# Top-p threshold search, first attention step: one ScalarE sum over all four tiles, masks placed ahead of the next block's refinement

A Trainium2 kernel in raw Bass, reviewed for correctness before it was run.

## The reference

~~~python
import numpy as np
import jax
import jax.numpy as jnp
def _softmax(x, axis=-1):
    return jax.nn.softmax(x, axis=axis)
def _gelu(x):
    return jax.nn.gelu(x, approximate=True)
def _silu(x):
    return jax.nn.silu(x)
def _sigmoid(x):
    return jax.nn.sigmoid(x)
def _layernorm(x, axis=-1, eps=1e-05):
    m = jnp.mean(x, axis=axis, keepdims=True)
    v = jnp.var(x, axis=axis, keepdims=True)
    return (x - m) / jnp.sqrt(v + eps)
def _scatter_add(tgt, idx, src, axis=0):
    return tgt.at[idx].add(src)
def _segment_sum(src, seg, n):
    return jax.ops.segment_sum(src, seg, n)
kernel_name = 'mk_adj_preln_d4_adj_r2_0abb9e'
def setup_inputs(seed: int=0):
    np.random.seed(seed)
    _w = jnp.asarray
    def _rec_inputs():
        import jax
        import jax.numpy as jnp
        _gk = jax.random.key(seed)
        x = -0.0005207 + 1.001 * jax.random.normal(jax.random.fold_in(_gk, 1), (2048, 128), jnp.float32)
        _w = (1.0 + jnp.arange(2048, dtype=jnp.float32)) ** (-0.5)
        _w = _w / _w.mean()
        _pij = jnp.clip(0.00390625 * _w[:, None] * _w[None, :], 0.0, 1.0)
        _a = jax.random.uniform(jax.random.fold_in(_gk, 2), (2048, 2048)) < _pij
        _a = jnp.logical_or(_a, jnp.eye(2048, dtype=bool))
        _af = _a.astype(jnp.float32)
        _af = _af * jax.random.uniform(jax.random.fold_in(_gk, 3), (2048, 2048), jnp.float32, 0.05, 1)
        adj = _af
        return (x, adj)
    x, adj = _rec_inputs()
    def _L0_gnn_setup():
        import jax, jax.numpy as jnp
        import numpy as np
        import math
        N = 4096
        FIN = 128
        FOUT = 128
        key = jax.random.key(seed)
        k1, k2, k3, k4 = jax.random.split(key, 4)
        x = jax.random.normal(k1, (N, FIN), dtype=jnp.float32)
        adj = jax.random.uniform(k2, (N, N), dtype=jnp.float32)
        stdv = 1.0 / math.sqrt(FOUT)
        W = jax.random.uniform(k3, (FIN, FOUT), minval=-stdv, maxval=stdv, dtype=jnp.float32)
        b = jax.random.uniform(k4, (FOUT,), minval=-stdv, maxval=stdv, dtype=jnp.float32)
        return {'input': x, 'adj': adj, 'W': W, 'b': b}
    _L0_gnn_all = _L0_gnn_setup()
    _L0_gnn_in = {k: v for k, v in _L0_gnn_all.items() if k in ('W', 'b')}
    del _L0_gnn_all
    def _L1_gnn_setup():
        import jax, jax.numpy as jnp
        import numpy as np
        D_IN = 128
        D_ATTN = 64
        STEPS = 2
        TOP_P = 0.9
        TAU = 1.0
        LN_EPS = 1e-05
        N_NODES = 4096
        def _top_p_attention(X, W1, W2, W3):
            q = X @ W1.T @ W2.T
            k = X @ W3.T
            logits = q @ k.T / TAU
            probs = jax.nn.softmax(logits, axis=-1)
            idx = jnp.argsort(-probs, axis=-1)
            sp = jnp.take_along_axis(probs, idx, axis=-1)
            cs = jnp.cumsum(sp, axis=-1)
            keep_sorted = cs - sp < TOP_P
            rows = jnp.arange(probs.shape[0])[:, None]
            mask = jnp.zeros(probs.shape, dtype=bool).at[rows, idx].set(keep_sorted)
            A = probs * mask
            return A / jnp.maximum(A.sum(-1, keepdims=True), 1e-12)
        key = jax.random.key(seed)
        ks = jax.random.split(key, 8)
        N, d, da, steps = (N_NODES, D_IN, D_ATTN, STEPS)
        X = jax.random.normal(ks[0], (N, d), dtype=jnp.float32)
        S = jax.random.uniform(ks[1], (N, N), dtype=jnp.float32)
        W1 = jax.random.normal(ks[2], (da, d), dtype=jnp.float32) / np.sqrt(d)
        W2 = jax.random.normal(ks[3], (da, da), dtype=jnp.float32) / np.sqrt(da)
        W3 = jax.random.normal(ks[4], (da, d), dtype=jnp.float32) / np.sqrt(d)
        U1 = jax.random.normal(ks[5], (steps, d, d), dtype=jnp.float32) / np.sqrt(d)
        U2 = jax.random.normal(ks[6], (steps, d, d), dtype=jnp.float32) / np.sqrt(d)
        ln_g = jnp.ones((d,), dtype=jnp.float32)
        ln_b = jnp.zeros((d,), dtype=jnp.float32)
        return {'X': X, 'S': S, 'W1': W1, 'W2': W2, 'W3': W3, 'U1': U1, 'U2': U2, 'ln_g': ln_g, 'ln_b': ln_b}
    _L1_gnn_all = _L1_gnn_setup()
    _L1_gnn_in = {k: v for k, v in _L1_gnn_all.items() if k in ('W1', 'W2', 'W3', 'U1', 'U2', 'ln_g', 'ln_b')}
    del _L1_gnn_all
    def _L2_gnn_setup():
        import jax, jax.numpy as jnp
        import numpy as np
        N = 4096
        E = 4096
        C = 128
        ALPHA = 0.1
        BETA = 0.5
        key = jax.random.key(seed)
        k1, k2, k3 = jax.random.split(key, 3)
        x_0 = jax.random.normal(k1, (N, C), dtype=jnp.float32)
        mask = (jax.random.uniform(k2, (N, E)) < 0.004).astype(jnp.float32)
        idx = jnp.arange(N)
        incidence_1 = mask.at[idx, idx].set(1.0)
        W = jax.random.normal(k3, (C, C), dtype=jnp.float32) / jnp.sqrt(C)
        return {'x_0': x_0, 'incidence_1': incidence_1, 'W': W}
    _L2_gnn_all = _L2_gnn_setup()
    _L2_gnn_in = {k: v for k, v in _L2_gnn_all.items() if k in ('W',)}
    del _L2_gnn_all
    def _L3_gnn_setup():
        import jax, jax.numpy as jnp
        import numpy as np
        MIN_NORM = 1e-15
        BALL_EPS = 1e-05
        C_IN = 1.0
        C_OUT = 1.0
        def _artanh(x):
            x = jnp.clip(x, -1.0 + 1e-07, 1.0 - 1e-07)
            return 0.5 * (jnp.log1p(x) - jnp.log1p(-x))
        def _norm(x):
            return jnp.maximum(jnp.linalg.norm(x, axis=-1, keepdims=True), MIN_NORM)
        def proj(x, c):
            norm = _norm(x)
            maxnorm = (1.0 - BALL_EPS) / jnp.sqrt(c)
            return jnp.where(norm > maxnorm, x / norm * maxnorm, x)
        def expmap0(u, c):
            sc = jnp.sqrt(c)
            un = _norm(u)
            return jnp.tanh(sc * un) * u / (sc * un)
        def logmap0(p, c):
            sc = jnp.sqrt(c)
            pn = _norm(p)
            return _artanh(sc * pn) * p / (sc * pn)
        def mobius_matvec(m, x, c):
            sc = jnp.sqrt(c)
            xn = _norm(x)
            mx = x @ m.T
            mxn = _norm(mx)
            res = jnp.tanh(mxn / xn * _artanh(sc * xn)) * mx / (mxn * sc)
            zero_row = jnp.all(mx == 0, axis=-1, keepdims=True)
            return jnp.where(zero_row, jnp.zeros((), dtype=res.dtype), res)
        def mobius_add(x, y, c):
            x2 = jnp.sum(x * x, axis=-1, keepdims=True)
            y2 = jnp.sum(y * y, axis=-1, keepdims=True)
            xy = jnp.sum(x * y, axis=-1, keepdims=True)
            num = (1.0 + 2.0 * c * xy + c * y2) * x + (1.0 - c * x2) * y
            denom = 1.0 + 2.0 * c * xy + c * c * x2 * y2
            return num / jnp.maximum(denom, MIN_NORM)
        key = jax.random.key(seed)
        k1, k2, k3, k4 = jax.random.split(key, 4)
        N, D_IN, D_OUT = (4096, 128, 128)
        x = proj(0.05 * jax.random.normal(k1, (N, D_IN), dtype=jnp.float32), C_IN)
        adj = jax.random.uniform(k2, (N, N), dtype=jnp.float32)
        adj = adj / jnp.sum(adj, axis=1, keepdims=True)
        bound = np.sqrt(2.0) * np.sqrt(6.0 / (D_IN + D_OUT))
        weight = jax.random.uniform(k3, (D_OUT, D_IN), dtype=jnp.float32, minval=-bound, maxval=bound)
        bias = 0.01 * jax.random.normal(k4, (D_OUT,), dtype=jnp.float32)
        return {'x': x, 'adj': adj, 'weight': weight, 'bias': bias}
    _L3_gnn_all = _L3_gnn_setup()
    _L3_gnn_in = {k: v for k, v in _L3_gnn_all.items() if k in ('weight', 'bias')}
    del _L3_gnn_all
    return {'x': x, 'adj': adj, 'L0_gnn_W': _L0_gnn_in['W'], 'L0_gnn_b': _L0_gnn_in['b'], 'L1_gnn_W1': _L1_gnn_in['W1'], 'L1_gnn_W2': _L1_gnn_in['W2'], 'L1_gnn_W3': _L1_gnn_in['W3'], 'L1_gnn_U1': _L1_gnn_in['U1'], 'L1_gnn_U2': _L1_gnn_in['U2'], 'L1_gnn_ln_g': _L1_gnn_in['ln_g'], 'L1_gnn_ln_b': _L1_gnn_in['ln_b'], 'L2_gnn_W': _L2_gnn_in['W'], 'L3_gnn_weight': _L3_gnn_in['weight'], 'L3_gnn_bias': _L3_gnn_in['bias']}
def reference(x, adj, L0_gnn_W, L0_gnn_b, L1_gnn_W1, L1_gnn_W2, L1_gnn_W3, L1_gnn_U1, L1_gnn_U2, L1_gnn_ln_g, L1_gnn_ln_b, L2_gnn_W, L3_gnn_weight, L3_gnn_bias):
    import jax
    import jax.numpy as jnp
    def _L0_gnn_ref(input, adj, W, b):
        import jax, jax.numpy as jnp
        import numpy as np
        import math
        N = 4096
        FIN = 128
        FOUT = 128
        A = adj + jnp.eye(adj.shape[0], dtype=adj.dtype)
        D = 1.0 / jnp.sqrt(jnp.sum(A, axis=1))
        A = A * D[:, None] * D[None, :]
        support = input @ W
        out = A @ support
        return jax.nn.relu(out + b)
    def _L1_gnn_ref(X, S, W1, W2, W3, U1, U2, ln_g, ln_b):
        import jax, jax.numpy as jnp
        import numpy as np
        D_IN = 128
        D_ATTN = 64
        STEPS = 2
        TOP_P = 0.9
        TAU = 1.0
        LN_EPS = 1e-05
        N_NODES = 4096
        def _top_p_attention(X, W1, W2, W3):
            q = X @ W1.T @ W2.T
            k = X @ W3.T
            logits = q @ k.T / TAU
            probs = jax.nn.softmax(logits, axis=-1)
            idx = jnp.argsort(-probs, axis=-1)
            sp = jnp.take_along_axis(probs, idx, axis=-1)
            cs = jnp.cumsum(sp, axis=-1)
            keep_sorted = cs - sp < TOP_P
            rows = jnp.arange(probs.shape[0])[:, None]
            mask = jnp.zeros(probs.shape, dtype=bool).at[rows, idx].set(keep_sorted)
            A = probs * mask
            return A / jnp.maximum(A.sum(-1, keepdims=True), 1e-12)
        N = X.shape[0]
        R = S + jnp.eye(N, dtype=X.dtype)
        R = R / R.sum(-1, keepdims=True)
        Z = jnp.zeros_like(X)
        Xf = X
        Xa = X
        for n in range(STEPS):
            A = _top_p_attention(Xa, W1, W2, W3)
            Xf = R @ Xf
            Xa = A @ Xa
            Z = Z + Xf @ U1[n].T + Xa @ U2[n].T
        h = X + Z
        mu = h.mean(-1, keepdims=True)
        var = jnp.mean((h - mu) ** 2, axis=-1, keepdims=True)
        return (h - mu) / jnp.sqrt(var + LN_EPS) * ln_g + ln_b
    def _L2_gnn_ref(x_0, incidence_1, W):
        import jax, jax.numpy as jnp
        import numpy as np
        N = 4096
        E = 4096
        C = 128
        ALPHA = 0.1
        BETA = 0.5
        m_0_1 = incidence_1.T @ x_0
        node_degree = jnp.sum(incidence_1, axis=1)
        edge_degree = node_degree @ incidence_1 / jnp.sum(incidence_1, axis=0)
        m_1_0 = incidence_1 @ (m_0_1 / jnp.sqrt(edge_degree)[:, None]) / jnp.sqrt(node_degree)[:, None]
        x_combined = (1.0 - ALPHA) * m_1_0 + ALPHA * x_0
        return (1.0 - BETA) * x_combined + BETA * (x_combined @ W.T)
    def _L3_gnn_ref(x, adj, weight, bias):
        import jax, jax.numpy as jnp
        import numpy as np
        MIN_NORM = 1e-15
        BALL_EPS = 1e-05
        C_IN = 1.0
        C_OUT = 1.0
        def _artanh(x):
            x = jnp.clip(x, -1.0 + 1e-07, 1.0 - 1e-07)
            return 0.5 * (jnp.log1p(x) - jnp.log1p(-x))
        def _norm(x):
            return jnp.maximum(jnp.linalg.norm(x, axis=-1, keepdims=True), MIN_NORM)
        def proj(x, c):
            norm = _norm(x)
            maxnorm = (1.0 - BALL_EPS) / jnp.sqrt(c)
            return jnp.where(norm > maxnorm, x / norm * maxnorm, x)
        def expmap0(u, c):
            sc = jnp.sqrt(c)
            un = _norm(u)
            return jnp.tanh(sc * un) * u / (sc * un)
        def logmap0(p, c):
            sc = jnp.sqrt(c)
            pn = _norm(p)
            return _artanh(sc * pn) * p / (sc * pn)
        def mobius_matvec(m, x, c):
            sc = jnp.sqrt(c)
            xn = _norm(x)
            mx = x @ m.T
            mxn = _norm(mx)
            res = jnp.tanh(mxn / xn * _artanh(sc * xn)) * mx / (mxn * sc)
            zero_row = jnp.all(mx == 0, axis=-1, keepdims=True)
            return jnp.where(zero_row, jnp.zeros((), dtype=res.dtype), res)
        def mobius_add(x, y, c):
            x2 = jnp.sum(x * x, axis=-1, keepdims=True)
            y2 = jnp.sum(y * y, axis=-1, keepdims=True)
            xy = jnp.sum(x * y, axis=-1, keepdims=True)
            num = (1.0 + 2.0 * c * xy + c * y2) * x + (1.0 - c * x2) * y
            denom = 1.0 + 2.0 * c * xy + c * c * x2 * y2
            return num / jnp.maximum(denom, MIN_NORM)
        h = proj(mobius_matvec(weight, x, C_IN), C_IN)
        hyp_bias = proj(expmap0(bias[None, :], C_IN), C_IN)
        h = proj(mobius_add(h, hyp_bias, C_IN), C_IN)
        x_tangent = logmap0(h, C_IN)
        support_t = adj @ x_tangent
        h = proj(expmap0(support_t, C_IN), C_IN)
        xt = jax.nn.relu(logmap0(h, C_IN))
        return proj(expmap0(xt, C_OUT), C_OUT)
    h = jnp.maximum(_layernorm(x, axis=-1), 0.0)
    x = x + _L0_gnn_ref(h, adj, L0_gnn_W, L0_gnn_b)
    h = jnp.maximum(_layernorm(x, axis=-1), 0.0)
    x = x + _L1_gnn_ref(h, adj, L1_gnn_W1, L1_gnn_W2, L1_gnn_W3, L1_gnn_U1, L1_gnn_U2, L1_gnn_ln_g, L1_gnn_ln_b)
    h = jnp.maximum(_layernorm(x, axis=-1), 0.0)
    x = x + _L2_gnn_ref(h, adj, L2_gnn_W)
    h = jnp.maximum(_layernorm(x, axis=-1), 0.0)
    x = x + _L3_gnn_ref(h, adj, L3_gnn_weight, L3_gnn_bias)
    return x
_drawn_inputs = setup_inputs
def setup_inputs(seed=0):
    import zlib
    import numpy as np
    out = dict(_drawn_inputs(seed))
    spreads = {'L1_gnn_ln_g': (1.0, 0.2), 'L1_gnn_ln_b': (0.0, 0.1)}
    factors = {}
    for name, (base, spread) in spreads.items():
        noise = np.random.default_rng([zlib.crc32(name.encode()), seed]).standard_normal(out[name].shape)
        drawn = base * np.exp(spread * noise) if base else spread * noise
        out[name] = jnp.asarray(drawn.astype(out[name].dtype))
    for name, factor in factors.items():
        out[name] = (out[name] * factor).astype(out[name].dtype)
    return out
~~~

## The kernel before

This version passed the check below.

Parts that the change does not touch are left out, as marked.

~~~python
from contextlib import ExitStack, contextmanager
import numpy as np
import concourse.bass as bass
from concourse import mybir
ALU = mybir.AluOpType
ACT = mybir.ActivationFunctionType
AX = mybir.AxisListType
F32 = mybir.dt.float32
I32 = mybir.dt.int32
U8 = mybir.dt.uint8
P = 128
N = 2048
NT = N // P
DA = 64
BK = 512
G = BK // P
NB = NT // G
STEPS = 2
TOP_P = 0.9
LN_EPS = 1e-5
CLIP0 = 0.02
Z90 = 1.2816
D90 = 0.1755
BEND = 8.0
REACH = 1.2
REACH_HI = 1.99
SOFT = (40.0, 20.0)
SUMS = (2, 3)
AHEAD = (10.0, 7.0)
ROUNDING = 2e-5
LEAN = 0.2
UNIT = 2 * P
UNITS = N // UNIT
UNITS_IN = (6, 2, 0, 0, 6, 2, 0, 0)
HALF = NT // 2
ABOVE = 1.0001
TOP = 8
TIE = 8
UNSURE = 4
WINDOW = 32
SETS = 8
MAXNORM = float(np.float32(1.0 - 1e-5))
CLIP = float(np.float32(1.0 - 1e-7))
ATANH_MAXNORM = 0.5 * float(np.log((1.0 + MAXNORM) / (1.0 - MAXNORM)))
TINY = 1e-15
W1T, W3T, W2T, U1T, U2T, L2WT, L3WT = 0, 1, 2, 3, 5, 7, 8
B0, LNG, LNB, B3 = 0, 1, 2, 3
class Steps:
# ... lines 49 to 61 left out
    @contextmanager
    def loop(self, i, trips, each):
        at = self.base + self.n
        self.base, self.n = at + i * each, 0
        yield
        assert self.n == each, (self.n, each)
        self.base, self.n = at + trips * each, 0
def over(ap, shape):
    return ap.unsqueeze(2).to_broadcast(shape)
def gnn_kernel(nc, x, adj, W0, b0, W1, W2, W3, U1, U2, ln_g, ln_b, L2W, L3W, b3, out):
# ... lines 72 to 74 left out
    keep_x1 = nc.dram_tensor("keep_x1", [N, P], F32).ap().rearrange("(t p) c -> p t c", p=P)
    keep_at = nc.dram_tensor("keep_at", [UNITS * P, NT * UNIT], F32).ap()\
        .rearrange("(u p) (j c) -> p u j c", p=P, c=UNIT)
    deg_dram = nc.dram_tensor("keep_degrees", [NT, P], F32).ap()
    with ExitStack() as ctx:
        def sb(name, shape, dt=F32):
            return ctx.enter_context(nc.sbuf_tensor(name, shape, dt))
        def sem(name):
            return ctx.enter_context(nc.semaphore(name))
        AT = sb("AT", [P, UNITS, NT, UNIT])
        row = AT[:, :, :, :].rearrange("p u j c -> p (u j c)").rearrange("p (r n) -> p r n", n=N)
        EA = sb("EA", [P, G, N])
        EB = row[:, 0:G, :]
        K = sb("K", [P, NT, P])
        hr = sb("hr", [P, NT, P])
        R = sb("R", [P, NT, P])
        XT = sb("XT", [P, N])
        XR = XT[:, :].rearrange("p (t c) -> p t c", c=P)
        keys = K[:, :, :].rearrange("p t c -> p (t c)")
        ST = [sb(f"ST{i}", [P, BK]) for i in range(2)]
        T = sb("T", [P, G, P])
        WT = sb("WT", [P, 9, P])
        BC = sb("BC", [P, 4, P])
# ... lines 98 to 108 left out
        L, LS = [lists[:, m * G * WINDOW:(m + 1) * G * WINDOW].rearrange("p (k e) -> p k e", k=G) for m in range(2)]
        CUT, MK = [row[:, 9, m * BK + BK // 2:m * BK + BK // 2 + G * (WINDOW - 1)].rearrange("p (k e) -> p k e", k=G)
                   for m in (1, 2)]
        V, CU = [lists[:, BK // 2 + m * G * TOP:BK // 2 + (m + 1) * G * TOP].rearrange("p (k e) -> p k e", k=G)
# ... lines 113 to 118 left out
        M = EA[:, 2, :].rearrange("p (t c) -> p t c", c=P)
        xs = EA[:, 1, 0:BK]
        hs = EA[:, 1, BK:2 * BK]
        U = EA[:, 0, :].rearrange("p (t c) -> p t c", c=P)
        rs = sb("rs", [P, NT])
# ... lines 124 to 134 left out
        Z = sb("Z", [P, 2, G])
# ... lines 136 to 164 left out
        kept_pos = [U[:, G * (q + 1):G * (q + 2), :] for q in range(2)]
        hy = EA[:, 1, 2 * BK:2 * BK + 12 * NT].rearrange("p (m t) -> p m t", t=NT)
        sqj = EA[:, 3, 0:BK].rearrange("p (k c) -> p k c", c=P)
        hm = EA[:, 1, 2 * BK + 12 * NT:2 * BK + 13 * NT].bitcast(I32)
        PS = ctx.enter_context(nc.psum_tensor("PS", [P, 8, BK], F32))
        def bank(b):
# ... lines 171 to 175 left out
        names = """in_x in_small ident_ok expo_ok wt_t wt_ok nat_sum nat_act at_t at_out pw_in pw_out h_ready h_t h_st
# ... lines 177 to 181 left out
            sure_steps ksum_ok mean_mm mean_ok lnz_ok gap_ok guess_steps guess_ok
            cs_ok at_saved un_half un_st un_t un_row un_pr un_z th_ok sum_ok roots_ok fin_sq bias_ok h2_t h2_st hw_mm x2_ok mask_ok
            ln_steps ln_sq ln_var ln_pow ln_root ln_y ln_t ln_ts ln_x ln_x2 h2_act diag_ok early_in x2_dma"""
        (in_x, in_small, ident_ok, expo_ok, wt_t, wt_ok, nat_sum, nat_act, at_t, at_out, pw_in, pw_out,
# ... lines 186 to 191 left out
         ksum_ok, mean_mm, mean_ok, lnz_ok, gap_ok, guess_steps, guess_ok,
         cs_ok, at_saved, un_half, un_st, un_t, un_row, un_pr, un_z, th_ok, sum_ok, roots_ok, fin_sq, bias_ok, h2_t, h2_st, hw_mm, x2_ok, mask_ok,
         ln_steps, ln_sq, ln_var, ln_pow, ln_root, ln_y, ln_t, ln_ts, ln_x, ln_x2, h2_act, diag_ok, early_in, x2_dma) = [sem(n) for n in names.split()]
        slab_in = [sem(f"slab_in{i}") for i in range(2)]
# ... lines 196 to 206 left out
        BOTH = (0, NB)
        MEANS = P
        LN_ROOTS = 3 * NB + 8
        AHEAD_BLOCKS = NB - 1
        RING = G * AHEAD_BLOCKS
        LN_ORDER = ((0, 0), (0, 1), (1, 0), (1, 1), (2, 0), (2, 1))
        ORDER = (2, 3, 1, 0)
        FRONT = (NT // 2, NT)
        REAR = (0, NT // 2)
        FINAL = (4, 5, 0, 3)
        ring = [row[:, r, :] for r in (14, 15, 11)]
        IN_EA = range(2 * G - 1, RING - 1)
        def natural(t):
            if t in IN_EA:
                return EA[:, t - IN_EA[0], :]
            return ring[t % 3] if t < RING else EB[:, t % G, :]
        def natural_in(t):
            if t in IN_EA:
                return nat_in[t - IN_EA[0]], 16 * (NB + 1)
            return (nat_ring[t % 3], 16 * (t // 3 + 1 if t < IN_EA[0] else 3)) if t < RING else (nat_eb[t % G], 16)
        def turned_at(b, h):
            return bank(4 + h)[:, 0:2 * P] if b == 2 else bank(7)[:, 2 * P:4 * P]
        def summed_at(b, h):
            return bank(6 + h)[:, 0:2 * P] if b == 2 else bank(7)[:, 2 * P:4 * P]
        x1_first = hr[:, G:2 * G, :]
        x2_first = hr[:, 2 * G:3 * G, :]
        early_g, early_b = hr[:, 3 * G, :], hr[:, 3 * G + 1, :]
        def normed_at(b, second):
            return LN_ORDER.index((b, second)) + 1
        def summed_by_act(t):
            return t % (2 * G) == 2 * G - 1
        def row_sum_done(t):
            by_act = sum(summed_by_act(s) for s in range(t + 1))
            return (nat_act, by_act) if summed_by_act(t) else (nat_sum, t + 1 - by_act)
        def half(gi, k):
            return 4 * (k % 2) if gi in BOTH else 0
        def sums_by(gi, m=0):
            step, g = gi // NB, gi % NB
            before = sum(2 * (SUMS[s] + 2 * (G - 1) * (NB - 1)) for s in range(step))
            return before + (2 * m if g == 0 else 2 * SUMS[step] + 2 * (G - 1) * (2 * (g - 1) + m))
        def thresholds_by(gi, m=0):
            step, g = gi // NB, gi % NB
            before = sum(SUMS[s] + 2 * (NB - 1) for s in range(step))
            return before + (m if g == 0 else SUMS[step] + 2 * (g - 1) + m)
        block = ctx.enter_context(nc.Block())
        raw = hr
        small = [(W0s, W0), (BC[:, B0, :], b0.unsqueeze(0).to_broadcast([P, P])), (raw[0:DA, 0, :], W1),
                 (raw[0:DA, 1, :], W3), (raw[0:DA, 2, 0:DA], W2), (raw[:, 3, :], U1[0]), (raw[:, 4, :], U1[1]),
                 (raw[:, 5, :], U2[0]), (raw[:, 6, :], U2[1]), (raw[:, 7, :], L2W), (raw[:, 8, :], L3W)]
        def blk_tiles(i):
            return bass.ds(i * G, G)
        @block.sync
        def _(sp):
            for s in range(G):
                sp.dma_start(EA[:, s, :], adj_tiles[:, s, :]).then_inc(nat_in[s], 16)
                if s == 0:
                    sp.dma_start(K[:, :, :], x_rows).then_inc(in_x, 16)
            for t in range(G, NT):
                done, count = row_sum_done(t - G)
                sp.wait_ge(at_t, 4 * (t - G + 1))
                sp.wait_ge(done, count)
                sp.dma_start(EA[:, t % G, :], adj_tiles[:, t, :]).then_inc(nat_in[t % G], 16)
            sp.wait_ge(deg_s, 1)
            sp.dma_start(deg_dram, ST[1][0:NT, 0:P]).then_inc(deg_d1, 16)
            sp.wait_ge(deg_d1, 16)
            sp.wait_ge(at_t, 4 * NT)
            sp.dma_start(EA[:, 3, :], deg_dram.rearrange("t p -> (t p)").unsqueeze(0).to_broadcast([P, N]))\
              .then_inc(deg_d2, 16)
            sp.wait_ge(at_out, 4 * NT + 4)
# ... lines 276 to 313 left out
            for t in IN_EA:
                natural_load(t)
            sp.wait_ge(sum_ok, sums_by(2 * NB - 1, 1) + 2 * (G - 1))
            for n, src in ((1, ln_g), (2, ln_b), (3, b3)):
                sp.dma_start(BC[:, n, :], src.unsqueeze(0).to_broadcast([P, P])).then_inc(bc_dma, 16)
# ... lines 319 to 421 left out
        def _(pe):
# ... lines 423 to 427 left out
            with pe.Fori(0, NB) as i:
                for s in range(G):
                    t = i * G + s
                    pe.wait_ge(nat_in[s], 16 * (i + 1))
                    for b in range(4):
                        pe.wait_ge(at_out, 4 * t + b + 1)
                        for k in range(4):
                            j = 4 * b + k
                            tr = turn(bank(4 + b)[:, k * P:(k + 1) * P], EA[:, s, j * P:(j + 1) * P])
                        tr.then_inc(at_t, 1)
                    if s == 2:
# ... lines 439 to 443 left out
                    if s == 3:
# ... lines 445 to 447 left out
                        for k in range(4):
                            mm = pe.matmul(bank(1)[:, k * P:(k + 1) * P], ST[0][:, k * P:(k + 1) * P], W0s,
                                           start=True, stop=True)
                        mm.then_inc(s_mm, 1)
            pe.wait_ge(at_out, 4 * NT + 4)
# ... lines 453 to 469 left out
            def unit_sums(u):
# ... lines 471 to 473 left out
                if u > 0:
                    pe.wait_ge(un_st, u)
                    pe.wait_ge(un_row, min(u, UNITS))
                left = hr if p == 0 else Xf
                for j in range(NT):
                    if j % HALF == 0:
                        pe.wait_ge(slab_in[j // HALF], 16 * (u + 1))
                    mm = pe.matmul(bank(6)[:, 2 * P:4 * P], left[:, j, :], slab[:, j, :],
                                   start=(j == 0), stop=(j == NT - 1))
                    if j == HALF - 1:
                        mm.then_inc(un_half, 1)
                    if j == 0:
                        for k in range(2):
                            pe.matmul(bank(6)[:, (2 + k) * P:(3 + k) * P], left[:, 2 * c + k, :], ident[:, :],
                                      start=False, stop=False)
                mm.then_inc(un_half, 1)
            def unit_rows(u):
# ... lines 491 to 499 left out
                for k in range(2):
                    mm = pe.matmul(bank(7)[:, (2 + k) * P:(3 + k) * P], st[:, k * P:(k + 1) * P], WT[:, U1T + p, :],
                                   start=True, stop=True)
                mm.then_inc(un_pr, 1)
            pe.wait_ge(wt_ok, 8)
# ... lines 505 to 513 left out
            def keys_of(n):
                pe.wait_ge(h_st, 1 + NB + n + 1)
                pe.matmul(bank(n), WT[:, W3T, :], XT[:, n * BK:(n + 1) * BK],
                          start=True, stop=True).then_inc(k_mm, 1)
            def first_query():
                pe.matmul(bank(7)[0:DA, :], WT[:, W1T, 0:DA], XT[:, 0:BK], start=True, stop=True).then_inc(t1_mm, 1)
            def second_query():
                pe.wait_ge(t1_out, 1)
                pe.matmul(bank(7), WT[0:DA, W2T, :], ST[0][0:DA, :], start=True, stop=True)\
                  .then_inc(q_mm, 1)
            MEANWHILE = {3: lambda: first_rows(2), 4: lambda: hr_turned(0), 5: lambda: hr_turned(1),
# ... lines 525 to 577 left out
            def logits(step, g, k):
# ... lines 579 to 590 left out
                mm.then_inc(logits_ok, 1)
            def unit(step, g, u, early=False):
                pe.wait_ge(mean_ok, NB * step + (2 if early else min(g + 3, NB)))
                if step + g > 0:
# ... lines 595 to 708 left out
            def later_keys(n):
                pe.wait_ge(exT_ok, G * (n + 1))
                pe.matmul(bank(n), WT[:, W3T, :], xaT[:, n * BK:(n + 1) * BK],
                          start=True, stop=True).then_inc(k_mm, 1)
            for step in range(STEPS):
                if step == 0:
# ... lines 715 to 838 left out
            PARTS = {1: 0, 11: 1, 14: 2}
# ... lines 840 to 871 left out
            for b in range(NB):
                for j in range(*REAR):
                    if b == 0:
                        pe.wait_ge(y_ok, 3 * NB - (0 if j < G else 1))
                    mm = pe.matmul(halves(FINAL[b]), XR[:, j, :], AT[:, 2 * b:2 * b + 2, j, :],
                                   start=False, stop=(j == REAR[1] - 1))
                    if b > 0 and j == 3:
                        last_rows(b - 1)
# ... lines 880 to 882 left out
        def _(act):
# ... lines 884 to 893 left out
            for i in range(NB):
                for s in range(G):
                    t = i * G + s
                    if summed_by_act(t):
                        done, count = row_sum_done(t)
                        act.wait_ge(nat_in[s], 16 * (i + 1))
                        if count > 1:
                            act.wait_ge(done, count - 1)
                        act.activation(row_junk, EA[:, s, :], ACT.Copy, accum_out=nd[:, t:t + 1]).then_inc(done, 1)
                    for b in range(4):
                        act.wait_ge(at_t, 4 * t + b + 1)
# ... lines 905 to 926 left out
            def column_sums(j0, j1):
                for j in range(j0, j1):
                    if j > 1:
                        act.wait_ge(sums, j - 1)
                    act.activation(EA[:, j % 2, :].rearrange("p (u c) -> p u c", c=UNIT), AT[:, :, j, :], ACT.Copy,
                                   accum_out=cs[:, j:j + 1]).then_inc(sums, 1)
            def first_out(b):
# ... lines 934 to 944 left out
            SUMS_BY = (0, 6, 11, 16)
# ... lines 946 to 994 left out
            def exponential(step, g, k):
                gi = NB * step + g
                E = EA if g % 2 == 0 else EB
# ... lines 998 to 1019 left out
            def sums_below(step, g, m, tiles):
                gi = NB * step + g
                E = EA if g % 2 == 0 else EB
                th = guesses[g % 2][:, 0, :]
                n = sums_by(gi, m)
                act.wait_ge(th_ok, thresholds_by(gi, m) + 1)
                n += 2 * tiles[0] if g > 0 else 0
                for k in tiles:
                    for f, func in enumerate((ACT.Relu, ACT.Sign)):
                        if n > 1:
                            act.wait_ge(sum_ok, n - 1)
                        act.activation(act_junk[f], E[:, k, :], func, scale=-1.0, bias=th[:, k:k + 1],
                                       accum_out=below[:, f, k:k + 1]).then_inc(sum_ok, 1)
                        n += 1
            def attend(step, g, k, between=None, normed=None, inside=None):
                gi = NB * step + g
                def result_out(k):
# ... lines 1037 to 1039 left out
                    copy(dst, bank(7)[:, 0:P]).then_inc(exT_ok, 1)
                    if normed is not None and k < 2:
                        turned_out(normed, k)
                    act.wait_ge(z_mm, c + 1)
# ... lines 1044 to 1046 left out
                    else:
                        act.activation(R[:, t, :], bank(7)[:, P:2 * P], ACT.Copy, accum_out=rs[:, t:t + 1])\
                           .then_inc(z_ok, 1)
                    if normed is not None and k in (1, 2):
                        summed_out(normed, k - 1)
                c = G * gi + k
# ... lines 1053 to 1118 left out
            for step in range(STEPS):
# ... lines 1120 to 1124 left out
                queries(step, 1)
                sums_below(step, 0, 0, (3,))
                u = sum(UNITS_IN[:NB * step])
                for g in range(NB):
                    last = sum(UNITS_IN[:NB * step + g + 1])
                    more = g < NB - 1
                    def unit_next():
# ... lines 1132 to 1135 left out
                    if more:
                        exponential(step, g + 1, 0)
                        if g == 0:
                            sums_below(step, 0, 1, (3,))
                    elif step == 0:
                        keys_of(1, 0)
                        keys_of(1, 1)
                        queries(1, 0)
                    normed = g - 2 if step == 1 and g > 1 else None
                    if normed is not None:
                        first_scaled(normed)
                    for k in range(G):
                        if g > 0:
                            attend(step, g - 1, k, (lambda: guess(step, g + 1)) if more and k == G - 1 else None, normed,
                                   inside=(lambda: exponential(step, g + 1, 1)) if more and k == 0 else None)
                        if g == 0 and k == 1 and SUMS[step] > 2:
                            sums_below(step, 0, 2, (3,))
                        if g == 0 and k > 0:
                            exponential(step, 1, k)
                        if g > 0 and more and 0 < k < G - 1:
                            exponential(step, g + 1, k + 1)
                        if g == 0:
                            if k == G - 1:
                                guess(step, 1)
                            unit_next()
                    if g < NB - 2:
                        queries(step, g + 2)
                    if more:
                        if normed == 0:
                            second_norm(0)
                            sums_below(step, g + 1, 0, (0,))
                            second_scaled(0)
                            sums_below(step, g + 1, 0, (1, 2))
                        else:
                            sums_below(step, g + 1, 0, (0, 1, 2))
                        unit_next()
                        if step == 1 and g > 0:
                            first_norm(g - 1)
                        sums_below(step, g + 1, 1, (0, 1))
                        unit_next()
                        sums_below(step, g + 1, 1, (2,))
                    while u < last:
                        unit_next()
                if step == 0:
                    keys_of(1, 2)
                else:
                    second_norm(1)
                    first_norm(2)
                    second_scaled(1)
                    first_scaled(2)
                    turned_out(2, 0)
                    turned_out(2, 1)
                    summed_out(2, 0)
                    summed_out(2, 1)
                    second_norm(2)
                    second_scaled(2)
                for k in range(G):
                    attend(step, NB - 1, k)
            for b in range(NB):
                act.wait_ge(h2_t, b + 1)
                copy(XT[:, b * BK:(b + 1) * BK], bank(4 + b)).then_inc(h2_st, 1)
            for n in range(NB):
                act.wait_ge(m_mm, NT)
                if n > 1:
                    act.wait_ge(m_t, n - 1)
# ... lines 1201 to 1257 left out
        def _(dve):
            v = Steps(dve, dve_steps)
            GP = [P, G, P]
            def tt(o, x0, x1, op):
                return dve.tensor_tensor(o, x0, x1, op)
            def ts(o, x0, s1, op1, s2=None, op2=None):
                return dve.tensor_scalar(o, x0, s1, s2, op1, op2) if op2 is not None else \
                    dve.tensor_scalar(o, x0, s1, None, op1)
            def stt(o, x0, s, op0, x1, op1, **k):
# ... lines 1267 to 1288 left out
            for i in range(NB):
                for s in range(G):
                    t = i * G + s
                    if not summed_by_act(t):
                        dve.wait_ge(nat_in[s], 16 * (i + 1))
                        total(nd[:, t:t + 1], EA[:, s, :]).then_inc(nat_sum, 1)
                    if s == 0:
                        dve.wait_ge(h_t, 1 + i)
# ... lines 1297 to 1324 left out
            dve.wait_ge(at_out, 4 * NT + 4)
            sq_mid = EA[:, 2, 0:BK].rearrange("p (k c) -> p k c", c=P)
            junk0 = EA[:, 2, BK:2 * BK].bitcast(U8).rearrange("p (u c) -> p u c", c=UNIT)
            degrees = EA[:, 3, :].rearrange("p (u c) -> p u c", c=UNIT)
            last_junk = T[:, :, :].rearrange("p k c -> p (k c)").bitcast(U8).rearrange("p (u c) -> p u c", c=UNIT)
            def edges(j0, j1):
                for j in range(j0, j1):
                    v(stt(junk0 if j < NT - 1 else last_junk, AT[:, :, j, :], 1.0, ALU.mult, degrees, ALU.mult, accum_out=es[:, j:j + 1]))
            EDGES_BY = (4, 7, 10, 12, 13)
# ... lines 1334 to 1376 left out
            guess_of = [Guess(rows_) for rows_ in guesses]
            def row_max(gi, k, odd=0):
                par, b = gi % 2, half(gi, odd)
                dve.wait_ge(logits_ok, G * gi + k + 1)
                v(dve.tensor_reduce(mxv[:, odd:odd + 1], PS[:, b:b + 4, :], AX.XY, ALU.max))
                ts(negmax[:, par, bass.ds(k, 1)], mxv[:, odd:odd + 1], -1.0, ALU.mult).then_inc(negmax_ok, 1)
            def row_maxima(gi):
                for k in range(G):
                    row_max(gi, k, k % 2)
                    if k == 0:
                        logit_mean(gi)
# ... lines 1388 to 1439 left out
            class Dyn:
                def __init__(self, sm_, reg, each):
                    self.sem, self.reg, self.each = sm_, reg, each
                    self.at, self.n = dve.snap(reg), 0
                def put(self, ins):
# ... lines 1445 to 1454 left out
                def end(self):
                    assert self.n == self.each, (self.n, self.each)
                    dve.reg_add(self.reg, self.reg, self.each)
            def any_row(w):
                w(dve.transpose(ft[:, :], fl[:, :]))
# ... lines 1460 to 1498 left out
                w(tt(s_(2), s_(2), s_(4), ALU.mult))
                w(tt(new[:, 1:5:3, :], twice(s_(2)), twice(br[:, 1, :]), ALU.add))
                w(tt(new[:, 0:6:5, :], new[:, 1:5:3, :], new[:, 1:5:3, :], ALU.mult))
            def more_rounds(E, gi, window):
                load_more()
                with dve.While(lambda: dve.snap(more[0])):
                    w = Dyn(round_steps, rounds, 38)
                    a_round(E, w, gi, window, [clip[:, 0:1], clip[:, 1:2]])
                    w.put(tt(s_(5), hi, lo, ALU.subtract))
                    w(ts(clip[:, 0:1], clip[:, 0:1], 1.25, ALU.mult, 0.5, ALU.min))
                    w.put(stt(s_(2), s_(5), 0.5, ALU.mult, lo, ALU.add))
                    w(ts(bi[:, :], clip[:, 0:1], 0.5, ALU.is_ge))
                    w.put(ts(clip[:, 1:2], clip[:, 0:1], -1.0, ALU.mult, 1.0, ALU.add))
                    w(dve.copy_predicated(new[:, 0:6:5, :], bi[:, :].unsqueeze(1).to_broadcast([P, 2, G]),
                                          twice(s_(2))))
                    unfinished(w, window)
                    w.end()
                    load_more()
            def mass_above(E, gi, k):
                v.put(stt(junks[k], E[:, k, :], guess_of[gi % 2].th[:, k:k + 1], ALU.is_ge, E[:, k, :],
                          ALU.mult, accum_out=Fv[:, k:k + 1]))
            def surplus(q):
                v(tt(q.fval, Fv[:, :], q.Tt, ALU.subtract))
            def surplus_below(q, gi, m):
                dve.wait_ge(sum_ok, sums_by(gi, m) + 2 * (1 if gi in BOTH else G - 1))
                v.put(stt(pa, below[:, 1, :], float(N), ALU.add, q.th, ALU.mult))
                v(tt(pb, below[:, 0, :], q.spare, ALU.add))
                v(stt(q.fval, pa, -0.5, ALU.mult, pb, ALU.add))
            def last_tile(q, gi):
                mass_above(EA if gi % 2 == 0 else EB, gi, G - 1)
                v.wait()
            def last_surplus(q):
                v(tt(q.fval[:, G - 1:G], Fv[:, G - 1:G], q.Tt[:, G - 1:G], ALU.subtract))
            def bounded(q):
                v(tt(is_neg[:, :], q.fval, q.margin, ALU.is_lt))
                v.put(dve.copy_predicated(q.th_neg, is_neg[:, :], q.th))
            def stepped(q, reach, least=-REACH):
                v(ts(q.step_u, q.step_u, reach, ALU.min, least, ALU.max))
                v.put(ts(pa, q.step_u, 2.0, ALU.add))
                v(ts(pb, q.step_u, -1.0, ALU.mult, 2.0, ALU.add))
                v.put(tt(pa, pa, q.th, ALU.mult))
                v(dve.reciprocal(pb, pb))
                v(tt(q.th, pa, pb, ALU.mult))
                v(tt(q.th, q.th, q.th_neg, ALU.min))
            def first_step(q):
                v.put(tt(pa, q.fval, q.rZ, ALU.mult))
                bounded(q)
                v.put(tt(q.step_u, q.fval, q.inv_slope, ALU.mult))
                v(ts(pa, pa, 1.0, ALU.add))
                v(dve.reciprocal(pa, pa))
                v(tt(q.step_u, q.step_u, pa, ALU.mult))
                stepped(q, REACH)
            def remember(q, m, step):
                v.put(ts(soft, q.th, SOFT[m], ALU.mult))
                v.put(stt(num, q.step_u, -1.0, ALU.mult, q.step_u, ALU.max))
                v.put(dve.tensor_copy(f_old, q.fval))
                if m == SUMS[step] - 2:
                    v.put(ts(ahead, q.th, AHEAD[step], ALU.mult))
            def weigh(q):
                v.put(tt(pa, soft, q.inv_slope, ALU.mult))
            def weighed():
                v.put(tt(num, num, pa, ALU.add))
            def next_step(q, last):
                v.put(tt(den, q.fval, f_old, ALU.subtract))
                bounded(q)
# ... lines 1564 to 1575 left out
            def shared_surplus(q, gi, m):
                surplus_below(q, gi, m)
                v(tt(q.fval[:, 0:G - 1], Fv[:, 0:G - 1], q.Tt[:, 0:G - 1], ALU.subtract))
            def third_sum(E, gi, between):
                q = guess_of[gi % 2]
                mass_above(E, gi, 0)
                remember(q, 1, gi // NB)
                if gi not in BOTH:
                    between()
                mass_above(E, gi, 1)
                v.wait(1)
                weigh(q)
                mass_above(E, gi, 2)
                v.wait(1)
                weighed()
                if gi in BOTH:
                    between()
                if gi in BOTH:
                    v.wait()
                    shared_surplus(q, gi, 2)
                else:
                    mass_above(E, gi, 3)
                    v.wait()
                    surplus(q)
                next_step(q, True)
            def first_sums(E, gi, between):
                q = guess_of[gi % 2]
                for k in range(G - 1):
                    mass_above(E, gi, k)
                v.wait()
                shared_surplus(q, gi, 0)
                first_step(q)
                dve.sem_inc(th_ok, 1)
                between()
                mass_above(E, gi, 0)
                remember(q, 0, gi // NB)
                mass_above(E, gi, 1)
                v.wait(1)
                weigh(q)
                mass_above(E, gi, 2)
                v.wait(1)
                weighed()
                v.wait()
                shared_surplus(q, gi, 1)
                next_step(q, SUMS[gi // NB] == 2)
                if SUMS[gi // NB] > 2:
                    dve.sem_inc(th_ok, 1)
            def under(w, E, bound, k, **kw):
# ... lines 1624 to 1698 left out
            def group(E, gi, left):
                q = guess_of[gi % 2]
                nq = guess_of[1 - gi % 2]
                def next_max(k):
                    if left > 0:
                        row_max(gi + 1, k, k % 2)
                if gi in BOTH:
                    def early():
                        logit_mean(gi + 1)
                        next_max(0)
                    first_sums(E, gi, early)
                if SUMS[gi // NB] > 2:
                    third_sum(E, gi, lambda: next_max(1))
                else:
                    next_max(1)
                for k in range(G):
                    if gi > 0:
                        dve.wait_ge(e_turned, 4 * (G * (gi - 1) + k + 1))
                    if gi not in BOTH and k == 0:
                        next_max(2)
                    under(v, E, q.th, k, accum_out=Lw[:, k:k + 1])
                    v.wait()
                    if gi not in BOTH and k == 1:
                        next_max(3)
                    if k == G - 1:
                        v.put(tt(q.fval, q.spare, Lw[:, :], ALU.subtract))
                    for s in range(SETS):
                        if s == SETS // 2 and k < 2 and gi in BOTH:
                            next_max(k + 2)
                        if s == SETS // 2 and k == 2 and left > 0:
                            guess_gap(gi + 1)
                        v.put(dve.max(tops[0][:, k, s * TOP:(s + 1) * TOP], cands[k][:, s * N // SETS:(s + 1) * N // SETS]))
                    if k == 2 and left > 0:
                        guess_first(gi + 1)
                        dve.sem_inc(th_ok, 1)
                v.wait()
                v.put(total(seen8, tops[0][:, :, TOP - 1:SETS * TOP:TOP], ALU.max))
                for m in range(WINDOW // TOP):
                    if m > 0:
                        for k in range(G):
                            v.put(dve.match_replace(tops[m % 2][:, k, :], L[:, k, (m - 1) * TOP:m * TOP],
                                                    tops[(m - 1) % 2][:, k, :], 0.0))
                        v.wait()
                    for k in range(G):
                        v.put(dve.max(L[:, k, m * TOP:(m + 1) * TOP], tops[m % 2][:, k, :]))
                    v.wait()
                if left > 1:
                    logit_mean(gi + 2)
                crossing_checked(q)
                doubtful()
                if left > 0:
                    last_tile(nq, gi + 1)
                    surplus_below(nq, gi + 1, 0)
                    last_surplus(nq)
                    first_step(nq)
                    dve.sem_inc(th_ok, 1)
                    remember(nq, 0, (gi + 1) // NB)
                if left > 1:
                    row_max(gi + 2, 0)
                load_more()
                if left > 0:
                    masked(v, E)
                with dve.If(dve.snap(more[0])):
                    if left > 0:
                        v.wait()
                    else:
                        m = Dyn(sure_steps, sures, G)
                        masked(m, E)
                        m.wait()
                        m.end()
                    load_more(UNSURE)
                    with dve.If(dve.snap(more[0])):
                        w = Dyn(sure_steps, sures, 52)
                        surely(w, E, gi)
                        w.settle()
                        w.end()
                    cut(E, q.Tt, left == 0)
                if left == 0:
                    for k in range(G):
                        stt(cands[k], E[:, k, :], s4[:, 0, k:k + 1], ALU.is_ge, E[:, k, :], ALU.mult,
                            accum_out=Sk[:, k:k + 1]).then_inc(mask_ok, 1)
                    dve.wait_ge(mask_ok, G * (gi // NB + 1))
                else:
                    v.wait()
                v(ts(Sk[:, :], Sk[:, :], 1e-12, ALU.max))
                dve.reciprocal(rS[:, gi % 2, :], Sk[:, :]).then_inc(kept_ok, 1)
                if left > 0:
                    v(tt(pa, soft, nq.inv_slope, ALU.mult))
                    v(tt(num, num, pa, ALU.add))
                    last_tile(nq, gi + 1)
                    surplus_below(nq, gi + 1, 1)
                    last_surplus(nq)
                    next_step(nq, SUMS[gi // NB] == 2)
            for step in range(STEPS):
                dve.wait_ge(k_out, 4 * (step + 1))
                total(ksum[:, :], ksum4[:, :]).then_inc(ksum_ok, 1)
                row_maxima(NB * step)
                guess_gap(NB * step)
                guess_first(NB * step)
                if step == 0:
                    dve.wait_ge(at_saved, 16 * UNITS)
                    dve.wait_ge(ps_mm, NB)
                dve.sem_inc(th_ok, 1)
                for g in range(NB):
                    group(EA if g % 2 == 0 else EB, NB * step + g, NB - 1 - g)
            dve.wait_ge(late_in, 16)
            dve.wait_ge(h2_act, RING)
            dve.wait_ge(bc_dma, 3 * 16)
            sq = [ST[q][:, :].rearrange("p (k c) -> p k c", c=P) for q in range(2)]
            def tiles(b):
                return slice(b * G, (b + 1) * G)
            def mean_of():
                v.wait()
                v(ts(sm[:, 1, :], sm[:, 0, :], 1.0 / P, ALU.mult))
            def squared(x0, scratch, q):
                for k in range(G):
                    v.put(stt(scratch[:, k, :], x0[:, k, :], 1.0, ALU.mult, x0[:, k, :], ALU.mult,
# ... lines 1816 to 2024 left out
_INS = ['x', 'adj', 'L0_gnn_W', 'L0_gnn_b', 'L1_gnn_W1', 'L1_gnn_W2', 'L1_gnn_W3', 'L1_gnn_U1', 'L1_gnn_U2',
        'L1_gnn_ln_g', 'L1_gnn_ln_b', 'L2_gnn_W', 'L3_gnn_weight', 'L3_gnn_bias']
def kernel(**inputs):
# ... lines 2028 to 2030 left out
    from concourse.bass_utils import run_bass_kernel_spmd as _run
    nc = _bacc.Bacc("TRN2", target_bir_lowering=False, num_devices=1)
    arrays, args = {}, []
    for name in _INS:
        a = _np.ascontiguousarray(inputs[name])
        arrays[f"in_{name}"] = a
        args.append(nc.dram_tensor(f"in_{name}", a.shape, _mybir.dt.from_np(a.dtype), kind="ExternalInput").ap())
    args.append(nc.dram_tensor("out", (N, P), F32, kind="ExternalOutput").ap())
# ... lines 2039 to 2042 left out
~~~

## The change

In the first attention step, ScalarE now makes the first threshold sum of each later block alone, over all four tiles. VectorE makes the second sum alone, over the same four tiles. VectorE no longer refines the next block's threshold before masking the current one, so the masks and the row-sum reciprocals reach TensorE and ScalarE sooner. The semaphore counts for sums and thresholds become step-dependent; the second step keeps its shared sums and its third sum.

~~~diff
--- before.py
+++ after.py
@@ -241,14 +241,16 @@
         def half(gi, k):
             return 4 * (k % 2) if gi in BOTH else 0
         def sums_by(gi, m=0):
             step, g = gi // NB, gi % NB
-            before = sum(2 * (SUMS[s] + 2 * (G - 1) * (NB - 1)) for s in range(step))
-            return before + (2 * m if g == 0 else 2 * SUMS[step] + 2 * (G - 1) * (2 * (g - 1) + m))
+            later = [G, 2 * (G - 1)]
+            before = sum(2 * (SUMS[s] + later[s] * (NB - 1)) for s in range(step))
+            return before + (2 * m if g == 0 else 2 * (SUMS[step] + later[step] * (g - 1) + (G - 1) * m))
         def thresholds_by(gi, m=0):
             step, g = gi // NB, gi % NB
-            before = sum(SUMS[s] + 2 * (NB - 1) for s in range(step))
-            return before + (m if g == 0 else SUMS[step] + 2 * (g - 1) + m)
+            each = [1, 2]
+            before = sum(SUMS[s] + each[s] * (NB - 1) for s in range(step))
+            return before + (m if g == 0 else SUMS[step] + each[step] * (g - 1) + m)
         block = ctx.enter_context(nc.Block())
         raw = hr
         small = [(W0s, W0), (BC[:, B0, :], b0.unsqueeze(0).to_broadcast([P, P])), (raw[0:DA, 0, :], W1),
                  (raw[0:DA, 1, :], W3), (raw[0:DA, 2, 0:DA], W2), (raw[:, 3, :], U1[0]), (raw[:, 4, :], U1[1]),
@@ -1165,16 +1167,20 @@
                             second_norm(0)
                             sums_below(step, g + 1, 0, (0,))
                             second_scaled(0)
                             sums_below(step, g + 1, 0, (1, 2))
+                        elif step == 0:
+                            sums_below(step, g + 1, 0, range(G))
                         else:
                             sums_below(step, g + 1, 0, (0, 1, 2))
                         unit_next()
                         if step == 1 and g > 0:
                             first_norm(g - 1)
-                        sums_below(step, g + 1, 1, (0, 1))
+                        if step == 1:
+                            sums_below(step, g + 1, 1, (0, 1))
                         unit_next()
-                        sums_below(step, g + 1, 1, (2,))
+                        if step == 1:
+                            sums_below(step, g + 1, 1, (2,))
                     while u < last:
                         unit_next()
                 if step == 0:
                     keys_of(1, 2)
@@ -1519,9 +1525,9 @@
                           ALU.mult, accum_out=Fv[:, k:k + 1]))
             def surplus(q):
                 v(tt(q.fval, Fv[:, :], q.Tt, ALU.subtract))
             def surplus_below(q, gi, m):
-                dve.wait_ge(sum_ok, sums_by(gi, m) + 2 * (1 if gi in BOTH else G - 1))
+                dve.wait_ge(sum_ok, sums_by(gi, m) + 2 * (1 if gi in BOTH else G if gi < NB else G - 1))
                 v.put(stt(pa, below[:, 1, :], float(N), ALU.add, q.th, ALU.mult))
                 v(tt(pb, below[:, 0, :], q.spare, ALU.add))
                 v(stt(q.fval, pa, -0.5, ALU.mult, pb, ALU.add))
             def last_tile(q, gi):
@@ -1745,16 +1751,17 @@
                 if left > 1:
                     logit_mean(gi + 2)
                 crossing_checked(q)
                 doubtful()
-                if left > 0:
+                masks_first = gi < NB
+                if left > 0 and not masks_first:
                     last_tile(nq, gi + 1)
                     surplus_below(nq, gi + 1, 0)
                     last_surplus(nq)
                     first_step(nq)
                     dve.sem_inc(th_ok, 1)
                     remember(nq, 0, (gi + 1) // NB)
-                if left > 1:
+                if left > 1 and not masks_first:
                     row_max(gi + 2, 0)
                 load_more()
                 if left > 0:
                     masked(v, E)
@@ -1781,15 +1788,32 @@
                 else:
                     v.wait()
                 v(ts(Sk[:, :], Sk[:, :], 1e-12, ALU.max))
                 dve.reciprocal(rS[:, gi % 2, :], Sk[:, :]).then_inc(kept_ok, 1)
-                if left > 0:
+                if left > 0 and masks_first:
+                    if left > 1:
+                        row_max(gi + 2, 0)
+                    surplus_below(nq, gi + 1, 0)
+                    first_step(nq)
+                    remember(nq, 0, gi // NB)
+                    NE = EA if (gi + 1) % 2 == 0 else EB
+                    mass_above(NE, gi + 1, 0)
+                    weigh(nq)
+                    mass_above(NE, gi + 1, 1)
+                    v.wait(1)
+                    weighed()
+                    mass_above(NE, gi + 1, 2)
+                    mass_above(NE, gi + 1, 3)
+                    v.wait()
+                    surplus(nq)
+                    next_step(nq, True)
+                elif left > 0:
                     v(tt(pa, soft, nq.inv_slope, ALU.mult))
                     v(tt(num, num, pa, ALU.add))
                     last_tile(nq, gi + 1)
                     surplus_below(nq, gi + 1, 1)
                     last_surplus(nq)
-                    next_step(nq, SUMS[gi // NB] == 2)
+                    next_step(nq, False)
             for step in range(STEPS):
                 dve.wait_ge(k_out, 4 * (step + 1))
                 total(ksum[:, :], ksum4[:, :]).then_inc(ksum_ok, 1)
                 row_maxima(NB * step)
~~~

## The check

The check is the build for the chip, then a run in the instruction-level simulator with its race detector on. The run must end, and the outputs must be finite and agree with the reference within bounds. The ways it can end:

A. it passes
B. a data race: two accesses to the same memory (SBUF, PSUM or DRAM) that nothing orders, a PSUM bank conflict among them
C. a semaphore race: a wait that different increments can meet, or an increment or clear that is not ordered with a wait and can change what the wait sees
D. deadlock or hang: instructions wait on each other for ever, whether the build finds the cycle, the simulator stops, or the run times out
E. NaN or inf turns up in an output or on the way
F. wrong values: finite, but they differ from the reference by more than the check allows
G. a read of memory that was never written or still holds another tile's data, or an access out of bounds
H. the build refuses the kernel: no space, an operand or instruction that the hardware rules do not allow, or a check of the builder such as low-precision accumulation
I. the chip stops the program with an error

## The review, before the run

**Sum counts (`sum_ok`).** In step 0, ScalarE makes 2·2 increments for block 0, then 8 for each of blocks 1 to 3, which is 28. `sums_by(4, 0)` gives 2·(2 + 4·3) = 28. For blocks 1 to 3 the bases are 4, 12 and 20. `surplus_below` waits for base + 2·G, so 12, 20 and 28. In step 1 `later` is 6, as before, and the visible sync-engine wait uses block 7. Safe.

**Threshold counts (`th_ok`).** Step 0 has one increment at the step's start, one in `first_sums`, and one at `k == 2` of groups 0, 1 and 2, which is 5. `thresholds_by(4, 0)` = 2 + 1·3 = 5. Blocks 1 to 3 wait for 3, 4 and 5. The dropped `sem_inc` matches `each = [1, 2]`. Safe.

**`below` and `th`.** ScalarE writes `below` only after `th_ok`, which follows VectorE's last read of it. VectorE rewrites `nq.th` in `first_step(nq)` only after all eight sums have landed. Safe.

**Tile 3 read by ScalarE.** `exponential(step, g + 1, 3)` precedes the sums in ScalarE's program. The threshold rests on the sums of all four tiles, through the guess. Safe as far as the shown code goes.

**Junk buffers.** `third_sum` already writes `junks[0..3]` at the start of groups 5 to 7, right after the previous group's masks. The new calls fall in the same phase of a group, so an overlap with `cands` is unlikely.

**Deadlock.** `row_max(gi + 2, 0)` now follows the masks and `kept_ok`. The masks wait for `e_turned` of the previous block, not for the exponential that this maximum releases. No cycle found. With `left == 0` the old code already went from `doubtful()` straight to `load_more()`.

**Same-engine order on VectorE.** This is the doubtful place. `v.put` appears to issue with an increment and no wait, `v(...)` issues and then waits, and `v.wait(1)` waits for all but the newest. The Steps body is left out, but `bounded` only works with this reading: `v(tt(is_neg...))` comes before a `put` that reads `is_neg`.

The new sequence after `first_step(nq)`, which ends waited, is:

1. `remember` puts `soft`
2. it puts `num`
3. it puts `f_old`
4. it puts `ahead`, since m = 0 = SUMS[0] − 2
5. `mass_above(NE, gi + 1, 0)` is put
6. `weigh(nq)` puts `tt(pa, soft, q.inv_slope, ALU.mult)`

Operation 6 reads `soft`, written by operation 1, and no wait stands between them. The first `v.wait(1)` comes only after `mass_above(NE, gi + 1, 1)`. It covers `pa` and `num` for `weighed()`, but comes too late for `soft`.

Both older users have that wait. `first_sums` and `third_sum` run `mass_above(E, gi, 1)`, `v.wait(1)`, `weigh(q)`, although four or more instructions already lie between. The old group code had `row_max` or the waits around the masks between `remember` and the read of `soft`.

The Trainium skill's VectorE page says that program order on this engine does not make a read-after-write safe without a semaphore. It also reports that one intervening instruction removed the stale read on the chip, so the values would probably be right. A detector that asks for a semaphore edge would still object, at group 0 of step 0, the first trip here.

**Numerics.** Step 0 still has two evaluations and the same update formulas. `surplus(nq)` reads all four columns of `Fv` after `v.wait()`. `next_step(nq, False)` in step 1 equals the old expression. Safe.

The least trusted place is `weigh(nq)` directly after `mass_above(NE, gi + 1, 0)`.

Chances: A 14%, B 75%, C 2%, D 4%, E 1%, F 2%, G 1%, H 1%, I 0%.

Forecast: B

## The result

The version failed with a data race.

~~~text
RaceCondition: Single-core race (core 0)
READ(se) without proper synchronization with prior op WRITE(se) which is DVE instruction #382, but this READ is only synchronized with DVE instructions through #381.
Prior Instruction I-6268 : DVE TensorScalarPtr wait:S[dve_steps]>=338 out=[dt.float32@se_set:[[72, 128], [1, 4]]] in=[dt.float32@AT_set+19420:[[32768, 128], [1, 4]], 40] op0=AluOpType.mult reverse0=False op1=AluOpType.bypass reverse1=False apply_transpose=False is_tensor_scalar_addr=False is_scalar_tensor_tensor=False is_tensor_tensor_scan=False negate_second_output=False  update:S[dve_steps]++1
Current Instruction I-6273 : DVE TensorTensor out=[dt.float32@se_set+12:[[72, 128], [1, 4]]] in=[dt.float32@se_set:[[72, 128], [1, 4]], dt.float32@AT_set+19436:[[32768, 128], [1, 4]]] op=AluOpType.mult  update:S[dve_steps]++1
~~~

## The repair

A later version passed the same check. Against the failing version:

~~~diff
--- before.py
+++ after.py
@@ -1791,23 +1791,24 @@
                 dve.reciprocal(rS[:, gi % 2, :], Sk[:, :]).then_inc(kept_ok, 1)
                 if left > 0 and masks_first:
                     if left > 1:
                         row_max(gi + 2, 0)
                     surplus_below(nq, gi + 1, 0)
                     first_step(nq)
                     remember(nq, 0, gi // NB)
                     NE = EA if (gi + 1) % 2 == 0 else EB
                     mass_above(NE, gi + 1, 0)
-                    weigh(nq)
                     mass_above(NE, gi + 1, 1)
                     v.wait(1)
+                    weigh(nq)
+                    mass_above(NE, gi + 1, 2)
+                    v.wait(1)
                     weighed()
-                    mass_above(NE, gi + 1, 2)
                     mass_above(NE, gi + 1, 3)
                     v.wait()
                     surplus(nq)
                     next_step(nq, True)
                 elif left > 0:
                     v(tt(pa, soft, nq.inv_slope, ALU.mult))
                     v(tt(num, num, pa, ALU.add))
                     last_tile(nq, gi + 1)
                     surplus_below(nq, gi + 1, 1)
~~~

## Why

**The fault.** VectorE reads `soft` with no wait after the instruction that wrote it. The new branch of `group` runs `remember(nq, 0, gi // NB)`, then `mass_above(NE, gi + 1, 0)`, then `weigh(nq)`. The first line of `remember` is `v.put(ts(soft, q.th, SOFT[m], ALU.mult))`, and `weigh` is `v.put(tt(pa, soft, q.inv_slope, ALU.mult))`.

The body of `Steps` is left out. Its use elsewhere fits one reading: `v.put` issues with an increment of `dve_steps` and does not wait, `v(...)` issues and waits, and `v.wait(1)` waits for all but the newest. The message agrees, since both printed instructions end in `S[dve_steps]++1` and the reader carries no wait.

**The message line by line.** The prior instruction multiplies four values per partition by the constant 40 and writes them at the start of `se`. `SOFT[0]` is 40.0, so this is the write of `soft` with `m` = 0. The current instruction multiplies those four values by another four and writes `se_set+12`, which is `weigh` writing `pa`.

The names run from I-6268 to I-6273, five apart. Code order gives:

1. `soft`
2. `num`
3. `f_old`
4. `ahead`, put because `SUMS[0] - 2` is 0
5. `mass_above(NE, gi + 1, 0)`
6. `weigh`

The sixth is five after the first, which fits.

The write of `soft` waits for `S[dve_steps]>=338`. In code order that is the wait after the last line of `stepped`, which `first_step` calls last: `v(tt(q.th, q.th, q.th_neg, ALU.min))`. That wait reaches instruction #381, and `soft` is #382. No later wait comes before `weigh`, so the reader is "only synchronized with DVE instructions through #381". The first `v.wait(1)` of the new branch stands after `weigh(nq)` and `mass_above(NE, gi + 1, 1)`, too late for `soft`.

**How the change made it.** In `third_sum`, its first `mass_above` and the calls of `between()` left aside, the order is `remember`, `mass_above(E, gi, 1)`, `v.wait(1)`, `weigh(q)`, `mass_above(E, gi, 2)`, `v.wait(1)`, `weighed()`. The new branch keeps the second half of that pattern and drops the first wait. The old `group` code also had waited instructions between `remember` and its read of `soft`, among them `v(ts(Sk[:, :], Sk[:, :], 1e-12, ALU.max))`. Moving `remember` below the masks removed them.

**The repair.** Moving `weigh(nq)` below `mass_above(NE, gi + 1, 1)` and the existing `v.wait(1)` is what removes the fault. That wait covers everything up to `mass_above(NE, gi + 1, 0)`, `soft` included.

The moved `mass_above(NE, gi + 1, 2)` and the added second `v.wait(1)` protect the next dependency. `weighed` reads `pa`, which `weigh` now writes after the first wait. With `mass_above(NE, gi + 1, 2)` as the newest instruction, the second wait covers `pa`.

This is a real semaphore wait between writer and reader, so it cures the race and does not merely hide it. `mass_above(NE, gi + 1, 3)` and what follows are unchanged. The step-dependent counts and the ScalarE sums are not in the repair, and the repaired version passed with them as they are.

A smaller change would be one `v.wait(1)` directly before the old `weigh(nq)`, keeping the later one (not run).

**Not settled.** The message does not name the loop trip. By code order the branch first runs in group 0 of step 0, but the 338 cannot be counted from the lines shown.

## On a chip

Probably only the checker objects: four instructions lie between the write and the read, and the Trainium skill's VectorE page reports that one intervening instruction removed the stale read it measured on trn2. Those measurements were of other operand shapes, and the same page says AWS's compiler treats such a read as needing a semaphore, so nothing shown guarantees the right values. The version was not run on a chip.

## The review in hindsight

The review was right in letter and place: it named "`weigh(nq)` directly after `mass_above(NE, gi + 1, 0)`". The deciding step was writing out the sequence after `first_step(nq)` call by call, then noting that the first `v.wait(1)` "comes too late for `soft`". Its six operations match the span from I-6268 to I-6273. It also inferred the meaning of `put` and `wait` from `bounded`, and compared with the two older users, which both wait before `weigh`.

One detail is wrong. It says that in the older users "four or more instructions already lie between". In `first_sums` in step 1, `ahead` is not put, because `m` is 0 and `SUMS[1] - 2` is 1, so only `num`, `f_old` and `mass_above(E, gi, 1)` lie between. The conclusion does not depend on it.

Its claim that the first trip would be group 0 of step 0 is plausible by code order, but the message does not confirm it.

## What to carry to other kernels

When instructions on one engine are reordered or moved past others, list each value written without a wait and find the wait that covers that write and stands before its first reader. Other instructions in between are not an ordering: four of them did not satisfy the race detector here. When a proven sequence of puts and partial waits is copied, keep every wait in it, and check that a wait for all but the newest has an unrelated newest instruction to leave out.
